# A change to a kernel

A Trainium2 kernel in raw Bass. Each change is traced through the code before it is run; then its result is given, and at the end why.

## The inputs

From the reference program:

~~~python
kernel_name = 'mk_metaformer_d1_conv_nchw128_r2_2fcd9e'
~~~

The reference program's inputs, by name, type and shape:

~~~text
x: float32 [4, 64, 32, 32]
L0_conv_offset_w: float32 [18, 64, 3, 3]
L0_conv_offset_b: float32 [18]
L0_conv_mask_w: float32 [9, 64, 3, 3]
L0_conv_mask_b: float32 [9]
L0_conv_weight: float32 [64, 64, 3, 3]
L0_conv_bn_gamma: float32 [64]
L0_conv_bn_beta: float32 [64]
L0_conv_bn_mean: float32 [64]
L0_conv_bn_var: float32 [64]
L0_ffn_sigma: float32 [16]
L0_ffn_phi: float32 [2048, 16]
L0_ffn_M_u: float32 [4, 3, 64, 64]
L0_ffn_M_phi_plus: float32 [4, 16, 64, 64]
L0_ffn_M_phi_minus: float32 [4, 16, 64, 64]
L0_ffn_log_weights: float32 [4]
L0_ffn_gumbel: float32 [4]
~~~

## The kernel

This version passes the check below. Parts that the changes do not touch are left out, as marked.

~~~python
import numpy as np
import concourse.bass as bass
from concourse import mybir
from contextlib import ExitStack
F32, F16, I32 = mybir.dt.float32, mybir.dt.float16, mybir.dt.int32
ALU, ACT, AX = mybir.AluOpType, mybir.ActivationFunctionType, mybir.AxisListType
P = 128
B, C, H, W = 4, 64, 32, 32
T = H * W
BP = B // 2
NJ = T // (2 * P)
NQ = BP * NJ
NR = 2 * NQ
BLK = 4
TAPS = 9
NOFF = 3 * TAPS
# ... lines 17 to 22 stand in the diff
BRANCHES = 4
HLEN = HALF + 2
HPAD = P + 2
HROW = HPAD + HALF + 2
START = 2
LN1_EPS, LN2_EPS, BN_EPS = 1e-6, 1e-5, 1e-5
# ... lines 29 to 32 left out
TAP_HALVES = (range(0, 5), range(5, 9))
# ... lines 34 to 36 left out
def metaformer_kernel(nc, x, offset_w, offset_b, mask_w, mask_b, weight, gamma, beta, mean, var,
                      sigma, phi, m_u, m_plus, m_minus, log_weights, gumbel, ident_in, grid_in, first_row_in, out):
    ctx = ExitStack()
    with ctx:
        def sb(name, shape, dt=F32):
            return ctx.enter_context(nc.sbuf_tensor(name, shape, dt))
        def sem(name):
            return ctx.enter_context(nc.semaphore(name))
        def dram(name, shape, dt=F32):
# ... lines 46 to 60 stand in the diff
        w_scaled = sb("w_scaled", [C, TAPS * C])
        w_main = sb("w_main", [P, 5, C])
        bn_col = sb("bn_col", [C, 2])
        bn_row = sb("bn_row", [P, 4, C])
        x_tok = sb("x_tok", [P, NQ, 2, 2, C])
        stat = sb("stat", [P, 6, 16])
        offs = sb("offs", [P, NQ, BLK, NOFF])
        mask = sb("mask", [P, NQ, BLK, TAPS])
        pos = sb("pos", [P, BLK, TAPS, 2])
        pos_i = sb("pos_i", [P, BLK, TAPS, 2], I32)
        corner = sb("corner", [P, BLK, TAPS, 2])
        frac = sb("frac", [P, BLK, TAPS, 2])
        anti = sb("anti", [P, BLK, TAPS, 2])
        my = sb("my", [P, 2, BLK, TAPS])
        idx_f = sb("idx_f", [P, BLK, TAPS])
        idx = sb("idx", [P, 2, BLK, TAPS], I32)
        G = sb("G", [P, BLK, TAPS, ROW])
        V = sb("V", [P, 2, TAPS * C])
        vT = sb("vT", [P, 2, 5, P])
# ... lines 80 to 94 left out
        mu_raw = sb("mu_raw", [C, BRANCHES, 3 * C])
# ... lines 96 to 99 left out
        filt = sb("filt", [P, K * 2 * HLEN])
        filt_h = filt[:].bitcast(F16).rearrange("s (k p h c) -> s k p h c", k=K, p=2, h=2)
        mixw = sb("mixw", [P, 4, 2, K * C])
        mixw_flat = mixw[:].rearrange("c s p k -> c (s p k)")
# ... lines 104 to 106 left out
        n_pad = n_pad_flat.rearrange("c (b y x) -> c b y x", b=BP, y=PH)
        off_ch = filt[:, late + 6408:late + 7432].rearrange("n (b s) -> n b s", b=2)
        w_raw = filt[0:C, late + 7432:late + 8008]
        x_ch = mixw_flat[:, 0:BP * T].rearrange("c (b t) -> c b t", b=BP)
# ... lines 111 to 126 stand in the diff
        s_x = [sem(f"s_x{i}") for i in range(BP)]
# ... lines 128 to 135 stand in the diff
        woff_ready, woff_turned, woff_copied = sem("woff_ready"), sem("woff_turned"), sem("woff_copied")
        w_ready, w_turned, w_copied = sem("w_ready"), sem("w_turned"), sem("w_copied")
        phi_turned, f_rows_ready, f_rows_stored = sem("phi_turned"), sem("f_rows_ready"), sem("f_rows_stored")
        diag_ready, f_scale_ready, f_scale_done = sem("diag_ready"), sem("f_scale_ready"), sem("f_scale_done")
        w_diag_ready, mats_summed, mu_summed = sem("w_diag_ready"), sem("mats_summed"), sem("mu_summed")
        mats_ready, mu_ready, uT_zeroed = sem("mats_ready"), sem("mu_ready"), sem("uT_zeroed")
        off_done, off_laid, off_turned, off_copied, mask_exp = (
            sem(n) for n in ("off_done", "off_laid", "off_turned", "off_copied", "mask_exp"))
        br_ready, br_exp = sem("br_ready"), sem("br_exp")
        idx_ready = sem("idx_ready")
        gathered = [sem(f"gathered{i}") for i in range(BLK)]
        v_ready = [sem(f"v_ready{i}") for i in range(2)]
        val_copied, y_done, y_exp, y_used, u_ready = (
            sem(n) for n in ("val_copied", "y_done", "y_exp", "y_used", "u_ready"))
        val_turned, y_convolved, y_copied = sem("val_turned"), sem("y_convolved"), sem("y_copied")
        u_turned, u_copied = sem("u_turned"), sem("u_copied")
        filt_loaded = [sem(f"filt_loaded{k}") for k in range(K)]
        conv_done = [sem(f"conv_done{i}") for i in range(2)]
        conv_copied = [sem(f"conv_copied{i}") for i in range(2)]
        pass_mixed, mixed_copied, pass_turned = sem("pass_mixed"), sem("mixed_copied"), sem("pass_turned")
        out_copied, out_stored = sem("out_copied"), [sem(f"out_stored{i}") for i in range(2)]
        dve_step = sem("dve_step")
        pool_marks, pe_marks, dve_marks, act_marks = (sem(f"{n}_marks") for n in ("pool", "pe", "dve", "act"))
# ... lines 159 to 174 stand in the diff
            sp.dma_start(first_row[:], first_row_in).then_inc(s_const, 16)
            sp.dma_start(off_bias[:, 0:2 * TAPS], ap(offset_b, 0, [[0, P], [1, 2 * TAPS]])).then_inc(s_const, 16)
# ... lines 177 to 220 stand in the diff
        def _(pool):
# ... lines 222 to 237 stand in the diff
        def _(dve):
            steps = [0]
            def link(ins):
                steps[0] += 1
                ins.then_inc(dve_step, 1)
                dve.wait_ge(dve_step, steps[0])
            def rsqrt(y, v, t):
                link(dve.tensor_scalar(t.bitcast(I32), v.bitcast(I32), 1, None, ALU.logical_shift_right))
                link(dve.tensor_scalar(y.bitcast(I32), t.bitcast(I32), -1.0, RSQRT_SEED, ALU.mult, ALU.add))
                for _ in range(3):
                    link(dve.scalar_tensor_tensor(t, y, -0.5, y, ALU.mult, ALU.mult))
                    link(dve.tensor_tensor(t, t, v, ALU.mult))
                    link(dve.scalar_tensor_tensor(y, t, 1.5, y, ALU.add, ALU.mult))
            for s in (*v_ready, y_used):
# ... lines 252 to 317 stand in the diff
                link(dve.tensor_tensor(br[:, 2, :], br[:, 0, :], br[:, 1, :], ALU.add))
                link(dve.tensor_reduce(br[:, 3, 0:1], br[:, 2, :], AX.X, ALU.max))
                dve.tensor_scalar(br[:, 4, :], br[:, 2, :], br[:, 3, 0:1], None, ALU.subtract).then_inc(br_ready, 1)
                for r in range(BRANCHES):
                    dve.memset(br[:, 8, r:r + 1], float(BRANCHES - r))
            def branch_weights():
# ... lines 324 to 348 left out
            def main_weights():
                dve.wait_ge(s_bn, 16 * 6)
                bn = bn_row[C:C + 1]
                tmp = expo[C:C + 1]
                link(dve.tensor_scalar(bn[:, 3, :], bn[:, 3, :], BN_EPS, None, ALU.add))
                rsqrt(tmp[:, 0, :], bn[:, 3, :], tmp[:, 1, :])
                link(dve.tensor_tensor(bn[:, 0, :], bn[:, 0, :], tmp[:, 0, :], ALU.mult))
                link(dve.tensor_tensor(bn[:, 2, :], bn[:, 2, :], bn[:, 0, :], ALU.mult))
                dve.tensor_tensor(w_main[C:C + 1, 4, :], bn[:, 1, :], bn[:, 2, :], ALU.subtract).then_inc(w_ready, 1)
                dve.wait_ge(s_w, 16)
                link(dve.tensor_scalar(bn_col[:, 1:2], bn_col[:, 1:2], BN_EPS, None, ALU.add))
                rsqrt(st2[0:C, 0, 0:1], bn_col[:, 1:2], st2[0:C, 1, 0:1])
                link(dve.tensor_tensor(bn_col[:, 0:1], bn_col[:, 0:1], st2[0:C, 0, 0:1], ALU.mult))
                dve.tensor_scalar(w_scaled[:].rearrange("o (t c) -> o t c", t=TAPS),
                                  w_raw.rearrange("o (c t) -> o t c", t=TAPS), bn_col[:, 0:1], None, ALU.mult
                                  ).then_inc(w_ready, 1)
# ... lines 365 to 379 left out
            def weigh(q, p, b2):
                k = 2 * p + b2
                dve.wait_ge(gathered[k], 16 * TAPS * (q + 1))
                g = G[:, k].rearrange("s t (n c) -> s (t n) c", c=C)
                w = wts[:, q % 2, k].rearrange("s t n -> s (t n)").unsqueeze(2).broadcast_to([P, 4 * TAPS, C])
                link(dve.tensor_tensor(g, g, w, ALU.mult))
                link(dve.tensor_tensor(G[:, k, :, 0:2 * C], G[:, k, :, 0:2 * C], G[:, k, :, 2 * C:4 * C], ALU.add))
                if b2 == 0:
                    dve.wait_ge(val_turned, START + 2 * q + p)
                dve.tensor_tensor(V[:, b2].rearrange("s (t c) -> s t c", c=C), G[:, k, :, 0:C], G[:, k, :, C:2 * C], ALU.add
                                  ).then_inc(v_ready[b2], 1)
# ... lines 391 to 399 left out
            def normalise(q, p):
# ... lines 401 to 411 left out
                dve.wait_ge(u_turned, START + r)
                link(dve.tensor_tensor(u, cen[:],
                                       st2[:, 4, :].unsqueeze(2).broadcast_to([P, 2, C]), ALU.mult))
                link(dve.tensor_scalar(hi, u, U_SCALE, None, ALU.mult))
                dve.scalar_tensor_tensor(lo, u, U_SCALE, hi, ALU.mult, ALU.subtract).then_inc(u_ready, 1)
# ... lines 417 to 455 stand in the diff
                if q + 1 < NQ:
                    weigh(q + 1, 0, 0)
                finish(q, 1)
                if q + 1 < NQ:
                    weigh(q + 1, 0, 1)
        @block.scalar
        def _(act):
            for i, v in enumerate((sigma, log_weights, gumbel)):
                dst = sig[:, 0, :] if i == 0 else br[:, i - 1, :]
                act.dma_start(dst, ap(v, 0, [[0, P], [1, K if i == 0 else BRANCHES]])).then_inc(s_small, 16)
            act.dma_start(w_raw, ap(weight, 0, [[C * TAPS, C], [1, C * TAPS]])).then_inc(s_w, 16)
            for i, v in enumerate((gamma, var)):
                act.dma_start(bn_col[:, i:i + 1], ap(v, 0, [[1, C], [1, 1]])).then_inc(s_bn, 16)
            for i, v in enumerate((gamma, beta, mean, var)):
                act.dma_start(bn_row[C:C + 1, i, :], ap(v, 0, [[C, 1], [1, C]])).then_inc(s_bn, 16)
            for s in (u_copied, *conv_copied):
# ... lines 472 to 521 stand in the diff
            def copy_values(r):
                act.wait_ge(val_turned, START + r + 1)
                for b2 in range(2):
                    act.copy(vT[:, b2, 0:4, :], val_ps[b2][:].rearrange("k (m s) -> k m s", m=4))
                act.copy(vT[0:C, :, 4, :], tail_ps[0:C, 0:256].rearrange("k (b s) -> k b s", b=2)).then_inc(val_copied, 1)
            def copy_convolved(r):
                act.wait_ge(y_convolved, r + 1)
                act.copy(y_chan[:], y_chan_ps).then_inc(y_copied, 1)
            def exp_y(r):
                act.wait_ge(y_done, r + 1)
                act.wait_ge(y_used, START + r)
                act.activation(expo[:], y_ps.rearrange("s (b c) -> s b c", b=2), ACT.Exp, scale=-1.0).then_inc(y_exp, 1)
            def copy_tokens(r):
                q, p = divmod(r, 2)
                act.wait_ge(u_turned, START + r + 1)
                act.copy(uT[:, p, q // NJ, 1 + P * (q % NJ):1 + P * (q % NJ) + P],
                         tok_ps[(q + p) % 2]).then_inc(u_copied, 1)
            copy_values(0)
# ... lines 540 to 550 stand in the diff
                    act.wait_ge(conv_done[b2], K * n + k + 1)
                    act.activation(u_conv[:, k % 2, b2], conv_ps[b2][:, 0:2 * P].rearrange("c (p a) -> c p a", p=2), ACT.Copy,
                                   scale=f_scale[:, k:k + 1]).then_inc(conv_copied[b2], 1)
# ... lines 554 to 562 left out
            for n in range(NQ):
# ... lines 564 to 582 left out
                act.copy(mixed[:], acc_ps[n % 2][:, 0:2 * P].rearrange("e (b a) -> e b a", b=2)).then_inc(mixed_copied, 1)
            store_pass(NQ - 1)
            for stored in out_stored:
                act.wait_ge(stored, 16 * NQ // 2)
        @block.tensor
        def _(pe):
# ... lines 589 to 603 stand in the diff
                                    ident[0:NOFF, 0:NOFF])
            last.then_inc(woff_turned, 1)
            pe.wait_ge(s_phi, 16)
            for par in range(2):
                for j in range(NJ):
                    last = pe.transpose(val_ps[par][0:K, P * j:P * j + P], phi_sb[:, j, par, :], ident)
            last.then_inc(phi_turned, 1)
# ... lines 611 to 668 stand in the diff
                        rows = slice(C * kh, C * kh + C)
                        b = 2 * p + kh
                        if r:
# ... lines 672 to 674 left out
                        pe.matmul(bank[b][:], w_diag[rows, r, 1 + p, :], m_raw[rows, r, 1],
                                  start=False, stop=(r == BRANCHES - 1), skip_group_check=True).then_inc(mats_summed, 1)
                if r:
# ... lines 678 to 686 stand in the diff
                rows = min(P, (TAPS - 2 * m) * C)
# ... lines 688 to 693 stand in the diff
                    pe.wait_ge(v_ready[b2], START + r + 1)
                pe.wait_ge(y_used, START + r)
                for b2 in range(2):
                    for m in range(4):
                        pe.transpose(val_ps[b2][:, P * m:P * m + P], V[:, b2, P * m:P * m + P], ident)
                    last = pe.transpose(tail_ps[0:C, P * b2:P * b2 + P], V[:, b2, 4 * P:4 * P + C], ident)
                last.then_inc(val_turned, 1)
            def convolve_values(r):
                pe.wait_ge(val_copied, r + 1)
                pe.sem_inc(pe_marks, 1)
                for m in range(5):
                    rows = min(P, (TAPS - 2 * m) * C + 1)
                    for b2 in range(2):
                        last = pe.matmul(y_chan_ps[C * b2:C * b2 + C, :], w_main[0:rows, m, :], vT[0:rows, b2, m, :],
                                         start=(m == 0), stop=(m == 4))
                last.then_inc(y_convolved, 1)
            def turn_convolved(r):
                pe.wait_ge(y_copied, r + 1)
                pe.transpose(y_ps, y_chan[:], ident).then_inc(y_done, 1)
            def turn_tokens(r):
                pe.wait_ge(u_ready, r + 1)
                pe.wait_ge(u_copied, START + r)
# ... lines 716 to 728 stand in the diff
                    half = slice(C * p, C * p + C)
                    for b2 in range(2):
                        last = pe.matmul(acc_ps[n % 2][C * b2:C * b2 + C, 2 * P + P * p:3 * P + P * p], ident[:, half],
                                         mixed[:, b2, :], start=False, stop=False, skip_group_check=True)
                last.then_inc(pass_turned, 1)
            for n in range(NQ):
# ... lines 735 to 768 left out
                def add_lags():
# ... lines 770 to 772 left out
                    for lag in range(3):
                        (src, shift), (src1, shift1) = [((p - lag) % 2, (p - lag) // 2) for p in range(2)]
                        for s, a0, a1 in ranges:
                            for b2 in range(2):
                                half = slice(C * b2, C * b2 + C)
                                u = uT[half, src, bp, 1 + P * j + shift + a0:1 + P * j + shift + a1]
                                u = bass.AP(u.tensor, u.offset, [u.ap[0], [(src1 - src) * BP * (1 + HALF) + shift1 - shift, 2], u.ap[-1]])
# ... lines 780 to 785 stand in the diff
                    convolve(k)
                    if k == ODD_TOKENS_AT:
                        turn_tokens(2 * n + 1)
# ... lines 789 to 814 left out
def constants():
    s = P - 1 - np.arange(P)
    grid = np.zeros((P, 2 * NJ, NOFF), np.float32)
    for j in range(NJ):
        for p in range(2):
# ... lines 820 to 826 stand in the diff
    import concourse.bacc as _bacc
    from concourse import mybir as _mybir
    from concourse.bass_utils import run_bass_kernel_spmd as _run
# ... lines 830 to 839 left out
~~~

## The check

Each version is built for the chip and then run in the instruction-level simulator with its race detector on. The run must end, and the outputs must be finite and agree with the reference within bounds. A version can fail by a data race, a semaphore race, a deadlock, NaN or inf, wrong values, a read of memory that it has not written, or a refusal by the build. The simulator fills memory that was never written with NaN and refuses most reads of bytes that still belong to an earlier tile.

## Change 1, to the kernel above

~~~diff
--- before.py
+++ after.py
@@ -17,6 +17,7 @@
 NCH = 32
 ROW = 4 * C
 SIDE = H + 1
+IMAGE = SIDE * W + 1
 PH, PW = H + 2, W + 2
 K = 16
 HALF = T // 2
@@ -46,15 +47,15 @@
             return nc.dram_tensor(name, shape, dt, kind="Internal").ap()
         def ap(a, offset, dims):
             return bass.AP(a.tensor, offset, dims)
-        padded = dram("padded", [B, PH, PW, C])
-        table = [dram(f"corner_table{i}", [2 * SIDE * SIDE, ROW]) for i in range(BP)]
+        table = [dram(f"corner_table{i}", [2 * IMAGE + 1, 2 * C]) for i in range(BP)]
+        corners = [t for t in table]
         hankel = dram("filter_rows", [K, 4, HROW], F16)
         ident_swap = sb("ident_swap", [P, 3, P])
         ident, swap = ident_swap[:, 0, :], ident_swap[:, 1, :]
         fold = ident_swap[:, 2, 0:C]
         grid = sb("grid", [P, 8, NOFF])
         first_row = sb("first_row", [P, BLK])
-        zeros = sb("zeros", [P, PW * C // 16])
+        zeros = sb("zeros", [C, 2 * C])
         ones = sb("ones", [K, P])
         off_bias = sb("off_bias", [P, NOFF])
         w_off = sb("w_off", [P, TAPS, NCH])
@@ -111,16 +112,17 @@
         x_rev = mixw_flat[:, BP * T:2 * BP * T].rearrange("c (b t) -> c b t", b=BP)
         w_off_dup = mixw_flat[0:NOFF, 4096:5248].rearrange("o (t h c) -> o t h c", t=TAPS, h=2)
         w_off_raw = mixw_flat[0:NOFF, 5248:5824]
-        f_rows = mixw_flat[0:K, 5824:5824 + 2 * HROW].bitcast(F16).rearrange("k (p h c) -> k p h c", p=2, h=2)
-        phi_sb = mixw_flat[:, 7112:7240].rearrange("s (j p k) -> s j p k", j=NJ, p=2)
+        centred, squared = filt[:, 0:16 * C], filt[:, 16 * C:32 * C]
+        f_rows = filt[0:K, 2048:2048 + 2 * HROW].bitcast(F16).rearrange("k (p h c) -> k p h c", p=2, h=2)
+        phi_sb = filt[:, 3400:3528].rearrange("s (j p k) -> s j p k", j=NJ, p=2)
         n_uT = sb("n_uT", [P, 2 * BP * (1 + HALF)])
         n_tok = n_uT[:, 0:NQ * 4 * C].rearrange("s (q b p c) -> s q b p c", q=NQ, b=2, p=2)
         uT = n_uT[:].rearrange("c (p b a) -> c p b a", p=2, b=BP)
         bank = [ctx.enter_context(nc.psum_tensor(f"bank{i}", [P, 512], F32)) for i in range(8)]
         conv_ps, acc_ps = bank[0:2], bank[2:4]
         val_ps, tail_ps = bank[4:6], bank[6]
-        off_bank = (bank[7], bank[4])
-        scale_ps = bank[5]
+        off_bank = ((bank[7], bank[3]), (bank[2], bank[3]))
+        scale_ps = bank[2]
         wts = bank[7][:, 0:2 * BLK * TAPS * 4].rearrange("s (z k t n) -> s z k t n", z=2, k=BLK, t=TAPS)
         tok_ps = [a[:, 256:256 + P] for a in acc_ps]
         y_ps, y_chan_ps = tail_ps[:, 256:256 + 2 * C], tail_ps[:, 384:384 + P]
@@ -128,8 +130,8 @@
         s_ident, s_const, s_woff, s_w, s_bn, s_phi, s_mats, s_small = (
             sem(n) for n in ("s_ident", "s_const", "s_woff", "s_w", "s_bn", "s_phi", "s_mats", "s_small"))
         ones_ready = sem("ones_ready")
-        zeroed, border_stored, padded_stored = sem("zeroed"), sem("border_stored"), [sem(f"padded_stored{i}") for i in range(BP)]
-        table_stored = [sem(f"table_stored{i}") for i in range(BP)]
+        zeroed, border_stored = sem("zeroed"), sem("border_stored")
+        table_stored = [[sem(f"table_stored{i}{j}") for j in range(2)] for i in range(BP)]
         x_reversed = sem("x_reversed")
         x_turned, x_copied, n_ready, n_turned, n_copied = (
             sem(n) for n in ("x_turned", "x_copied", "n_ready", "n_turned", "n_copied"))
@@ -159,16 +161,21 @@
         N_SMALL = 3
         N_MATS = 5 * BRANCHES
         block = ctx.enter_context(nc.Block())
-        def load_matrices(engine, i, m):
-            for r in range(BRANCHES):
+        def load_matrices(engine, i, m, branches):
+            for r in branches:
                 for kh in range(2):
                     engine.dma_start(m_raw[C * kh:C * kh + C, r, i, :].rearrange("d (k e) -> d k e", k=8),
                                      ap(m, (r * K + 8 * kh) * C * C, [[C, C], [C * C, 8], [1, C]])).then_inc(s_mats, 16)
+        def store_image(engine, bp, b2, cy):
+            engine.wait_ge(n_ready, b2 + 1 if bp == 0 else 3)
+            for x1 in range(2):
+                first = 1 + b2 * IMAGE + (H - 8 * NJ + 1 - cy) * W + x1
+                engine.dma_start(ap(table[bp], first * 2 * C + cy * C, [[4 * C, P], [8 * W * 2 * C, NJ], [1, C]]),
+                                 n_tok[:, NJ * bp:NJ * bp + NJ, b2, x1, :]).then_inc(table_stored[bp][b2], 16)
         @block.sync
         def _(sp):
+            sp.dma_start(x_ch[:, 0, :], ap(x, 0, [[T, P], [1, T]])).then_inc(s_x[0], 16)
             sp.dma_start(ident_swap[:], ident_in).then_inc(s_ident, 16)
-            for bp in range(BP):
-                sp.dma_start(x_ch[:, bp, :], ap(x, bp * 2 * C * T, [[T, P], [1, T]])).then_inc(s_x[bp], 16)
             sp.dma_start(w_off_raw[0:2 * TAPS, :], ap(offset_w, 0, [[C * TAPS, 2 * TAPS], [1, C * TAPS]])).then_inc(s_woff, 16)
             sp.dma_start(w_off_raw[2 * TAPS:NOFF, :], ap(mask_w, 0, [[C * TAPS, TAPS], [1, C * TAPS]])).then_inc(s_woff, 16)
             sp.dma_start(grid[:], grid_in).then_inc(s_const, 16)
@@ -177,44 +184,35 @@
             sp.dma_start(off_bias[:, 2 * TAPS:NOFF], ap(mask_b, 0, [[0, P], [1, TAPS]])).then_inc(s_const, 16)
             sp.dma_start(phi_sb, ap(phi, 0, [[2 * K, P], [2 * P * K, NJ], [1, 2 * K]]).rearrange("s j (p k) -> s j p k", p=2)
                          ).then_inc(s_phi, 16)
+            sp.dma_start(x_ch[:, 1, :], ap(x, 2 * C * T, [[T, P], [1, T]])).then_inc(s_x[1], 16)
             sp.wait_ge(zeroed, 1)
-            edge = PW * C
-            for b in range(B):
-                for r in (0, PH - 1):
-                    sp.dma_start(ap(padded, (b * PH + r) * edge, [[edge // 16, 16], [1, edge // 16]]),
-                                 zeros[0:16, :]).then_inc(border_stored, 16)
-            for col in (0, PW - 1):
-                sp.dma_start(ap(padded, edge + col * C, [[PH * edge, B], [edge, H], [1, C]]),
-                             zeros[:, 0:C]).then_inc(border_stored, 16)
-            load_matrices(sp, 0, m_plus)
-            sp.wait_ge(border_stored, 16 * (2 * B + 2))
-            def store_table(bp):
-                sp.wait_ge(n_ready, bp + 1)
-                for j in range(NJ):
-                    for b2 in range(2):
-                        b = 2 * bp + b2
-                        dst = ap(padded, ((b * PH + 1 + H - 8 * (j + 1)) * PW + 1) * C, [[edge, 8], [2 * C, 16], [1, 2 * C]])
-                        sp.dma_start(dst, n_tok[:, 4 * bp + j, b2].rearrange("s p c -> s (p c)")).then_inc(padded_stored[bp], 16)
-                sp.wait_ge(padded_stored[bp], 16 * 2 * NJ)
-                for b2 in range(2):
-                    for cy in range(2):
-                        sp.dma_start(ap(table[bp], b2 * SIDE * SIDE * ROW + cy * 2 * C, [[SIDE * ROW, SIDE], [ROW, SIDE], [1, 2 * C]]),
-                                     ap(padded, ((2 * bp + b2) * PH + cy) * edge, [[edge, SIDE], [C, SIDE], [1, 2 * C]])
-                                     ).then_inc(table_stored[bp], 16)
+            for bp in range(BP):
+                for first in (2 * C, 2 * C * (1 + H * W) + C):
+                    sp.dma_start(ap(table[bp], first, [[IMAGE * 2 * C, 2], [2 * C, W], [1, C]]), zeros[:, 0:C]
+                                 ).then_inc(border_stored, 16)
+                sp.dma_start(ap(table[bp], 0, [[IMAGE * 2 * C, 3], [1, 2 * C]]), zeros[0:3, :]).then_inc(border_stored, 16)
+            load_matrices(sp, 0, m_plus, range(BRANCHES))
+            store_image(sp, 0, 0, 0)
+            store_image(sp, 0, 1, 0)
+            load_matrices(sp, 1, m_minus, range(2, BRANCHES))
+            for r in range(BRANCHES):
+                sp.dma_start(mu_raw[:, r, :].rearrange("d (i e) -> d i e", i=3),
+                             ap(m_u, r * 3 * C * C, [[C, C], [C * C, 3], [1, C]])).then_inc(s_mats, 16)
+            for b2 in range(2):
+                for cy in range(2):
+                    store_image(sp, 1, b2, cy)
             def load_filters(ks):
                 for k in ks:
                     sp.dma_start(filt_h[:, k].rearrange("s p h c -> s (p h) c"),
                                  ap(hankel, k * 4 * HROW + HPAD - 2 - (P - 1), [[1, P], [HROW, 4], [1, HLEN]])
                                  ).then_inc(filt_loaded[k], 16)
-            store_table(0)
             sp.wait_ge(f_rows_ready, 1)
             sp.dma_start(ap(hankel, 0, [[4 * HROW, K], [1, 4 * HROW]]), f_rows.rearrange("k p h c -> k (p h c)")
                          ).then_inc(f_rows_stored, 16)
             sp.wait_ge(f_rows_stored, 16)
             load_filters(range(8))
-            store_table(1)
             sp.wait_ge(mats_summed, 4 * BRANCHES)
-            sp.wait_ge(off_turned, BP)
+            sp.wait_ge(off_turned, 2 * BP)
             sp.wait_ge(w_ready, 2)
             load_filters(range(8, K))
         @block.gpsimd
@@ -222,16 +220,20 @@
             pool.memset(zeros[:], 0.0).then_inc(zeroed, 1)
             pool.memset(n_pad_flat, 0.0)
             pool.memset(w_off[:], 0.0).then_inc(zeroed, 1)
+            pool.wait_ge(border_stored, 16 * 3 * BP)
             for bp in range(BP):
-                pool.wait_ge(table_stored[bp], 16 * 4)
                 for q in range(4 * bp, 4 * bp + 4):
-                    pool.wait_ge(idx_ready, q + 1)
+                    if q:
+                        pool.wait_ge(idx_ready, q + 2)
                     for k in range(BLK):
                         pool.wait_ge(v_ready[k % 2], START + 2 * q + k // 2 - 1)
-                        pool.sem_inc(pool_marks, 1)
+                        if q == 0 and k < 2:
+                            pool.wait_ge(idx_ready, k + 1)
+                        if q % NJ == 0 and k < 2:
+                            pool.wait_ge(table_stored[bp][k], 16 * 4)
                         for tap in range(TAPS):
                             pool.indirect_dma_start(
-                                G[:, k, tap, :], None, table[bp],
+                                G[:, k, tap, :], None, corners[bp],
                                 bass.IndirectOffsetOnAxis(ap=idx[:, q % 2, k, tap:tap + 1], axis=0)
                             ).then_inc(gathered[k], 16)
         @block.vector
@@ -252,66 +254,73 @@
                 dve.sem_inc(s, START)
             dve.memset(ones[:], 1.0).then_inc(ones_ready, 1)
             dve.memset(f_rows, 0.0)
-            for bp in range(BP):
+            def reverse_pixels(bp):
                 dve.wait_ge(s_x[bp], 16)
                 dve.tensor_copy(x_rev[:, bp, :], x_ch[:, bp, ::-1]).then_inc(x_reversed, 1)
+            reverse_pixels(0)
             dve.wait_ge(s_woff, 32)
             raw = w_off_raw.rearrange("o (c t) -> o t c", t=TAPS)
             dve.tensor_copy(w_off_dup[:, :, 0, :], raw)
             dve.tensor_copy(w_off_dup[:, :, 1, :], raw).then_inc(woff_ready, 1)
-            def normalise_pixels(bp):
-                qs = slice(4 * bp, 4 * bp + 4)
-                xs = x_tok[:, qs].rearrange("s q p b c -> s (q p b) c")
-                ns = n_tok[:, qs, :, ::-1].rearrange("s q b p c -> s q p b c")
-                tmp = V[:].rearrange("s b n -> s (b n)")[:, 0:16 * C].rearrange("s (g c) -> s g c", c=C)
-                cent = vT[:].rearrange("s b m n -> s (b m n)")[:, 0:16 * C].rearrange("s (g c) -> s g c", c=C)
+            def normalise_pixels(bp, b2s):
+                g = 8 * len(b2s)
+                images = slice(b2s[0], b2s[-1] + 1)
+                at = slice(8 * b2s[0], 8 * b2s[0] + g)
+                qs = slice(NJ * bp, NJ * bp + NJ)
+                xs = x_tok[:, qs, :, images].rearrange("s q p b c -> s (q p) b c")
+                cent = centred[:, C * 8 * b2s[0]:C * (8 * b2s[0] + g)].rearrange("s (g b c) -> s g b c", g=8, c=C)
+                tmp = squared[:, C * 8 * b2s[0]:C * (8 * b2s[0] + g)].rearrange("s (g b c) -> s g b c", g=8, c=C)
+                st = [stat[:, i, at].rearrange("s (g b) -> s g b", g=8) for i in range(6)]
+                shape = [P, 8, len(b2s), C]
                 dve.wait_ge(x_copied, 2 * (bp + 1))
-                link(dve.tensor_reduce(stat[:, 0, :], xs, AX.X, ALU.add))
-                link(dve.tensor_scalar(stat[:, 1, :], stat[:, 0, :], 1.0 / C, None, ALU.mult))
-                link(dve.tensor_tensor(cent, xs, stat[:, 1, :].unsqueeze(2).broadcast_to([P, 16, C]), ALU.subtract))
+                link(dve.tensor_reduce(st[0], xs, AX.X, ALU.add))
+                link(dve.tensor_scalar(st[1], st[0], 1.0 / C, None, ALU.mult))
+                link(dve.tensor_tensor(cent, xs, st[1].unsqueeze(3).broadcast_to(shape), ALU.subtract))
                 link(dve.tensor_tensor(tmp, cent, cent, ALU.mult))
-                link(dve.tensor_reduce(stat[:, 2, :], tmp, AX.X, ALU.add))
-                link(dve.tensor_scalar(stat[:, 3, :], stat[:, 2, :], 1.0 / C, LN1_EPS, ALU.mult, ALU.add))
-                rsqrt(stat[:, 4, :], stat[:, 3, :], stat[:, 5, :])
-                c5 = cent.rearrange("s (q p b) c -> s q p b c", q=4, p=2)
-                r5 = stat[:, 4, :].rearrange("s (q p b) -> s q p b", q=4, p=2)
-                for p in range(2):
-                    last = dve.tensor_tensor(n_tok[:, qs, :, 1 - p, :], c5[:, :, p], r5[:, :, p].unsqueeze(3).broadcast_to([P, 4, 2, C]), ALU.mult)
+                link(dve.tensor_reduce(st[2], tmp, AX.X, ALU.add))
+                link(dve.tensor_scalar(st[3], st[2], 1.0 / C, LN1_EPS, ALU.mult, ALU.add))
+                rsqrt(stat[:, 4, at], stat[:, 3, at], stat[:, 5, at])
+                for b2 in b2s:
+                    for p in range(2):
+                        last = dve.tensor_tensor(n_tok[:, qs, b2, 1 - p, :][:, ::-1],
+                                                 cent.rearrange("s (q p) b c -> s q p b c", p=2)[:, :, p, b2 - b2s[0]],
+                                                 st[4].rearrange("s (q p) b -> s q p b", p=2)[:, :, p, b2 - b2s[0]].unsqueeze(2).broadcast_to([P, NJ, C]),
+                                                 ALU.mult)
                 last.then_inc(n_ready, 1)
-            def offsets(bp):
-                dve.wait_ge(off_turned, bp + 1)
-                for b2 in range(2):
-                    dst = offs[:, 4 * bp:4 * bp + 4, b2::2, :].rearrange("s (g j) p n -> s g (j p) n", g=2)
-                    src = off_bank[bp][:, 256 * b2:256 * b2 + 256].rearrange("s (m g n) -> s g m n", m=4, g=2)
-                    last = dve.tensor_tensor(dst, grid[:].rearrange("s (g m) n -> s g m n", g=2), src[:, :, :, 0:NOFF], ALU.subtract)
-                last.then_inc(off_copied, 1)
-                dve.wait_ge(off_copied, bp + 1)
+            def offsets(bp, b2):
+                dve.wait_ge(off_turned, 2 * bp + b2 + 1)
+                dst = offs[:, 4 * bp:4 * bp + 4, b2::2, :].rearrange("s (g j) p n -> s g (j p) n", g=2)
+                src = off_bank[bp][b2][:, 0:256].rearrange("s (m g n) -> s g m n", m=4, g=2)
+                dve.tensor_tensor(dst, grid[:].rearrange("s (g m) n -> s g m n", g=2), src[:, :, :, 0:NOFF], ALU.subtract).then_inc(off_copied, 1)
+                dve.wait_ge(off_copied, 2 * bp + b2 + 1)
             def masks(bp):
                 m = mask[:, 4 * bp:4 * bp + 4].rearrange("s q k t -> s (q k t)")
                 dve.wait_ge(mask_exp, bp + 1)
                 link(dve.tensor_scalar(m, m, 1.0, None, ALU.add))
                 link(dve.reciprocal(m, m))
-            def positions(q, masks=None):
-                slot = q % 2
-                o, mk = offs[:, q], mask[:, q]
-                pk = pos[:].rearrange("s k t a -> s k (t a)")
-                link(dve.tensor_scalar(pk, o[:, :, 0:2 * TAPS], 0.0, float(H + 1), ALU.max, ALU.min))
-                link(dve.tensor_copy(pos_i[:], pos[:]))
-                link(dve.tensor_tensor(corner[:], pos_i[:], pos[:], ALU.is_gt))
-                link(dve.tensor_tensor(corner[:], pos_i[:], corner[:], ALU.subtract))
-                link(dve.tensor_scalar(corner[:], corner[:], float(H), None, ALU.min))
-                dve.tensor_tensor(frac[:], pos[:], corner[:], ALU.subtract)
-                link(dve.scalar_tensor_tensor(idx_f[:], corner[:, :, :, 0], float(SIDE), corner[:, :, :, 1], ALU.mult, ALU.add))
-                dve.tensor_tensor(idx[:, slot], idx_f[:], first_row[:].unsqueeze(2).broadcast_to([P, BLK, TAPS]), ALU.add
+            def positions(q, ks=slice(0, BLK)):
+                o = offs[:, q, ks, 0:2 * TAPS].rearrange("s k (t a) -> s k t a", a=2)
+                n = o.shape[1]
+                at, at_i, low = pos[:, ks], pos_i[:, ks], corner[:, ks]
+                link(dve.tensor_scalar(at, o, 0.0, float(H + 1), ALU.max, ALU.min))
+                link(dve.tensor_copy(at_i, at))
+                link(dve.tensor_tensor(low, at_i, at, ALU.is_gt))
+                link(dve.tensor_tensor(low, at_i, low, ALU.subtract))
+                link(dve.tensor_scalar(low, low, float(H), None, ALU.min))
+                dve.tensor_tensor(frac[:, ks], at, low, ALU.subtract)
+                link(dve.scalar_tensor_tensor(idx_f[:, ks], low[:, :, :, 0], float(W), low[:, :, :, 1], ALU.mult, ALU.add))
+                dve.tensor_tensor(idx[:, q % 2, ks], idx_f[:, ks], first_row[:, ks].unsqueeze(2).broadcast_to([P, n, TAPS]), ALU.add
                                   ).then_inc(idx_ready, 1)
-                if masks:
-                    masks()
+            def weights(q):
+                slot, mk = q % 2, mask[:, q]
                 link(dve.tensor_scalar(anti[:], frac[:], -1.0, 1.0, ALU.mult, ALU.add))
+                dve.scalar_tensor_tensor(anti[:, :, :, 1], corner[:, :, :, 1], 0.5, anti[:, :, :, 1], ALU.is_gt, ALU.mult)
+                dve.scalar_tensor_tensor(frac[:, :, :, 1], corner[:, :, :, 1], W - 0.5, frac[:, :, :, 1], ALU.is_lt, ALU.mult)
                 dve.tensor_tensor(my[:, 0], mk, anti[:, :, :, 0], ALU.mult)
                 link(dve.tensor_tensor(my[:, 1], mk, frac[:, :, :, 0], ALU.mult))
                 for cy in range(2):
-                    dve.tensor_tensor(wts[:, slot, :, :, 2 * cy], my[:, cy], anti[:, :, :, 1], ALU.mult)
-                    last = dve.tensor_tensor(wts[:, slot, :, :, 2 * cy + 1], my[:, cy], frac[:, :, :, 1], ALU.mult)
+                    dve.tensor_tensor(wts[:, slot, :, :, cy], my[:, cy], anti[:, :, :, 1], ALU.mult)
+                    last = dve.tensor_tensor(wts[:, slot, :, :, 2 + cy], my[:, cy], frac[:, :, :, 1], ALU.mult)
                 link(last)
             def branch_logits():
                 dve.wait_ge(s_small, 16 * N_SMALL)
@@ -417,39 +426,49 @@
             def finish(q, p):
                 activate(q, p)
                 normalise(q, p)
+            normalise_pixels(0, (0,))
+            normalise_pixels(0, (1,))
+            reverse_pixels(1)
             dve.wait_ge(s_const, 64)
             link(dve.tensor_tensor(grid[:], grid[:], off_bias[:].unsqueeze(1).broadcast_to([P, 8, NOFF]), ALU.subtract))
-            normalise_pixels(0)
             branch_logits()
+            offsets(0, 0)
+            positions(0, slice(0, BLK, 2))
+            branch_weights()
+            offsets(0, 1)
+            positions(0, slice(1, BLK, 2))
+            masks(0)
+            weights(0)
+            positions(1)
+            weights(1)
+            normalise_pixels(1, (0, 1))
+            weigh(0, 0, 0)
+            main_weights()
+            weigh(0, 0, 1)
             filter_rows()
+            offsets(1, 0)
+            offsets(1, 1)
+            dve.wait_ge(n_ready, 3)
+            dve.memset(vT[C:C + 1, :, 4, :], 1.0).then_inc(ones_ready, 1)
+            weigh(0, 1, 0)
+            finish(0, 0)
+            weigh(0, 1, 1)
             spectrum_scales()
-            offsets(0)
-            positions(0, lambda: masks(0))
-            branch_weights()
-            normalise_pixels(1)
-            dve.wait_ge(n_ready, BP)
-            dve.memset(vT[C:C + 1, :, 4, :], 1.0).then_inc(ones_ready, 1)
-            main_weights()
-            weigh(0, 0, 0)
-            offsets(1)
-            positions(1)
-            weigh(0, 0, 1)
-            dve.wait_ge(n_turned, 4)
-            dve.wait_ge(padded_stored[1], 16 * 2 * NJ)
-            dve.memset(uT[:, :, :, 0:1], 0.0).then_inc(uT_zeroed, 1)
             dve.wait_ge(f_scale_ready, 1)
             dve.scalar_tensor_tensor(f_scale[:], scale_ps[:, 0:K], 1.0 / U_SCALE, sig[:, 3, :], ALU.mult, ALU.mult
                                      ).then_inc(f_scale_done, 1)
-            weigh(0, 1, 0)
-            finish(0, 0)
-            weigh(0, 1, 1)
+            dve.wait_ge(n_turned, 8)
+            for b2 in range(2):
+                dve.wait_ge(table_stored[1][b2], 16 * 4)
+            dve.memset(uT[:, :, :, 0:1], 0.0).then_inc(uT_zeroed, 1)
+            finish(0, 1)
             masks(1)
             weigh(1, 0, 0)
-            finish(0, 1)
             weigh(1, 0, 1)
             for q in range(1, NQ):
                 if q + 1 < NQ:
                     positions(q + 1)
+                    weights(q + 1)
                 weigh(q, 1, 0)
                 finish(q, 0)
                 weigh(q, 1, 1)
@@ -472,50 +491,54 @@
                 act.sem_inc(s, START)
             act.wait_ge(ones_ready, 1)
             act.activation(f_max[:, 0:1], ones[:, 0:1], ACT.Exp)
-            for g in range(4):
-                bp, jj = divmod(g, 2)
-                act.wait_ge(x_turned, g + 1)
-                act.copy(x_tok[:, 4 * bp + 2 * jj:4 * bp + 2 * jj + 2].rearrange("s q p b c -> s (q p b c)"),
-                         bank[g][:]).then_inc(x_copied, 1)
+            def copy_pixels(bp):
+                for jj in range(2):
+                    act.wait_ge(x_turned, 2 * bp + jj + 1)
+                    act.copy(x_tok[:, 4 * bp + 2 * jj:4 * bp + 2 * jj + 2].rearrange("s q p b c -> s (q p b c)"),
+                             bank[jj][:]).then_inc(x_copied, 1)
+            copy_pixels(0)
             act.wait_ge(woff_turned, 1)
             act.wait_ge(zeroed, 2)
             act.copy(w_off[:, :, 0:NOFF], bank[6][:, 0:TAPS * NOFF].rearrange("c (t n) -> c t n", t=TAPS)).then_inc(woff_copied, 1)
-            load_matrices(act, 1, m_minus)
-            for r in range(BRANCHES):
-                act.dma_start(mu_raw[:, r, :].rearrange("d (i e) -> d i e", i=3),
-                              ap(m_u, r * 3 * C * C, [[C, C], [C * C, 3], [1, C]])).then_inc(s_mats, 16)
-            def lay_out_normalised(bp):
+            load_matrices(act, 1, m_minus, range(2))
+            store_image(act, 0, 0, 1)
+            def lay_out_normalised(bp, b2):
+                half = slice(C * b2, C * b2 + C)
                 for jj in range(2):
-                    act.wait_ge(n_turned, 2 * bp + jj + 1)
+                    act.wait_ge(n_turned, 2 * (2 * bp + b2) + jj + 1)
                     for p in range(2):
-                        last = act.copy(n_pad[:, bp, 17 - 16 * jj:33 - 16 * jj, 2 - p:2 - p + W - 1:2],
-                                        bank[2 + jj][:, 256 * p:256 * p + 256].rearrange("c (y x) -> c y x", x=16))
+                        last = act.copy(n_pad[half, bp, 17 - 16 * jj:33 - 16 * jj, 2 - p:2 - p + W - 1:2],
+                                        bank[2 + jj][half, 256 * p:256 * p + 256].rearrange("c (y x) -> c y x", x=16))
                     last.then_inc(n_copied, 1)
-            def lay_out_offsets(bp):
-                act.wait_ge(off_done, bp + 1)
+            def lay_out_offsets(bp, b2):
+                act.wait_ge(off_done, 2 * bp + b2 + 1)
                 if bp:
-                    act.wait_ge(off_turned, bp)
-                act.copy(off_ch[:, 0, :], bank[0][:])
-                act.copy(off_ch[:, 1, :], bank[1][:]).then_inc(off_laid, 1)
+                    act.wait_ge(off_turned, b2 + 1)
+                act.copy(off_ch[:, b2, :], bank[b2][:]).then_inc(off_laid, 1)
             def exp_masks(bp):
-                act.wait_ge(off_copied, bp + 1)
+                act.wait_ge(off_copied, 2 * (bp + 1))
                 qs = slice(4 * bp, 4 * bp + 4)
                 act.activation(mask[:, qs].rearrange("s q k t -> s (q k) t"),
                                offs[:, qs].rearrange("s q k n -> s (q k) n")[:, :, 2 * TAPS:NOFF], ACT.Exp).then_inc(mask_exp, 1)
-            lay_out_normalised(0)
+            lay_out_normalised(0, 0)
+            lay_out_offsets(0, 0)
+            store_image(act, 0, 1, 1)
+            lay_out_normalised(0, 1)
             act.wait_ge(br_ready, 1)
             act.activation(br[:, 5, :], br[:, 4, :], ACT.Exp, accum_out=br[:, 3, 1:2]).then_inc(br_exp, 1)
-            lay_out_offsets(0)
+            lay_out_offsets(0, 1)
             exp_masks(0)
-            act.wait_ge(f_rows_stored, 16)
+            copy_pixels(1)
             for r in range(BRANCHES):
                 for b in range(4):
                     act.wait_ge(mats_summed, 4 * r + b + 1)
                     act.copy(mixw[:, 3 - r, b // 2, 512 * (b % 2):512 * (b % 2) + 512], bank[b][:]).then_inc(mats_ready, 1)
                 act.wait_ge(mu_summed, r + 1)
                 act.copy(mu[:, 3 - r].rearrange("d i e -> d (i e)"), bank[6][:, 0:3 * C]).then_inc(mu_ready, 1)
-            lay_out_normalised(1)
-            lay_out_offsets(1)
+            for b2 in range(2):
+                lay_out_normalised(1, b2)
+            for b2 in range(2):
+                lay_out_offsets(1, b2)
             act.wait_ge(w_turned, 1)
             act.copy(w_main[:, 0:4, :], bank[6][:, 0:4 * C].rearrange("k (t o) -> k t o", t=4))
             act.copy(w_main[0:C, 4, :], bank[6][0:C, 4 * C:5 * C]).then_inc(w_copied, 1)
@@ -540,11 +563,11 @@
             copy_convolved(0)
             exp_y(0)
             exp_masks(1)
-            act.wait_ge(uT_zeroed, 1)
-            copy_tokens(0)
             copy_values(1)
             copy_convolved(1)
             exp_y(1)
+            act.wait_ge(uT_zeroed, 1)
+            copy_tokens(0)
             act.wait_ge(f_scale_done, 1)
             def copy_products(n, k):
                 for b2 in range(2):
@@ -589,15 +612,17 @@
             for s in (val_turned, u_turned):
                 pe.sem_inc(s, START)
             pe.wait_ge(s_ident, 16)
-            for g in range(4):
-                bp, jj = divmod(g, 2)
-                if jj == 0:
-                    pe.wait_ge(x_reversed, bp + 1)
-                for j2 in range(2):
-                    for p in range(2):
-                        t = T - 255 - 256 * (2 * jj + j2) - p
-                        last = pe.transpose(bank[g][:, P * (2 * j2 + p):P * (2 * j2 + p) + P], x_rev[:, bp, t:t + 255:2], ident)
-                last.then_inc(x_turned, 1)
+            def turn_pixels(bp):
+                pe.wait_ge(x_reversed, bp + 1)
+                if bp:
+                    pe.wait_ge(off_laid, 2)
+                for jj in range(2):
+                    for j2 in range(2):
+                        for p in range(2):
+                            t = T - 255 - 256 * (2 * jj + j2) - p
+                            last = pe.transpose(bank[jj][:, P * (2 * j2 + p):P * (2 * j2 + p) + P], x_rev[:, bp, t:t + 255:2], ident)
+                    last.then_inc(x_turned, 1)
+            turn_pixels(0)
             pe.wait_ge(woff_ready, 1)
             for t in range(TAPS):
                 last = pe.transpose(bank[6][:, NOFF * t:NOFF * t + NOFF], w_off_dup[:, t].rearrange("o h c -> o (h c)"),
@@ -611,58 +636,53 @@
             def keep_warm(n):
                 for _ in range(n):
                     pe.matmul(bank[6][:, 0:3 * P], ident, ident_swap[:].rearrange("s m c -> s (m c)"), start=True, stop=True)
-            def turn_normalised(bp):
-                pe.wait_ge(n_ready, bp + 1)
-                pe.wait_ge(x_copied, 4)
+            def turn_normalised(bp, b2):
+                pe.wait_ge(n_ready, b2 + 1 if bp == 0 else 3)
                 if bp:
                     pe.wait_ge(mats_ready, 4 * BRANCHES)
                 for jj in range(2):
                     for j2 in range(2):
                         for p in range(2):
-                            for b2 in range(2):
-                                last = pe.matmul(bank[2 + jj][C * b2:C * b2 + C, 256 * p + P * (1 - j2):256 * p + P * (1 - j2) + P],
-                                                 n_tok[:, 4 * bp + 2 * jj + j2, b2, 1 - p, :], ident, start=True, stop=True)
+                            last = pe.matmul(bank[2 + jj][C * b2:C * b2 + C, 256 * p + P * (1 - j2):256 * p + P * (1 - j2) + P],
+                                             n_tok[:, NJ * bp + NJ - 1 - 2 * jj - j2, b2, 1 - p, :], ident, start=True, stop=True)
                     last.then_inc(n_turned, 1)
-            def convolve_offsets(bp):
-                pe.wait_ge(n_copied, 2 * (bp + 1))
-                if bp:
-                    pe.wait_ge(off_laid, bp)
-                pe.wait_ge(woff_copied, 1)
+            def convolve_offsets(bp, b2):
+                half = slice(C * b2, C * b2 + C)
+                pe.wait_ge(n_copied, 2 * (2 * bp + b2 + 1))
                 for t in range(len(TAP_HALVES[0])):
-                    for b2 in range(2):
-                        for tg in range(2):
-                            if t == len(TAP_HALVES[tg]):
-                                continue
-                            tap = TAP_HALVES[tg][t]
-                            dy, dx = divmod(tap, 3)
-                            for jj in range(2):
-                                half = slice(C * b2, C * b2 + C)
-                                y0, x0 = 18 - 16 * jj - dy, 2 - dx
-                                a = n_pad[half, bp, y0:y0 + 16, x0:x0 + W - 1:2]
-                                a = bass.AP(a.tensor, a.offset, [a.ap[0], [1, 2], *a.ap[1:]])
-                                group = NCH * (2 * tg + jj)
-                                last = pe.matmul(bank[b2][group:group + NCH, :], w_off[half, tap, :], a,
-                                                 start=(t == 0), stop=(tap == TAP_HALVES[tg][-1]))
+                    for tg in range(2):
+                        if t == len(TAP_HALVES[tg]):
+                            continue
+                        tap = TAP_HALVES[tg][t]
+                        dy, dx = divmod(tap, 3)
+                        for jj in range(2):
+                            y0, x0 = 18 - 16 * jj - dy, 2 - dx
+                            a = n_pad[half, bp, y0:y0 + 16, x0:x0 + W - 1:2]
+                            a = bass.AP(a.tensor, a.offset, [a.ap[0], [1, 2], *a.ap[1:]])
+                            group = NCH * (2 * tg + jj)
+                            last = pe.matmul(bank[b2][group:group + NCH, :], w_off[half, tap, :], a,
+                                             start=(t == 0), stop=(tap == TAP_HALVES[tg][-1]))
                 last.then_inc(off_done, 1)
-            def turn_offsets(bp):
-                pe.wait_ge(off_laid, bp + 1)
-                if bp:
-                    pe.wait_ge(off_copied, bp)
-                for b2 in range(2):
-                    for j2 in range(2):
-                        for p in range(2):
-                            col = 64 * (4 * b2 + 2 * j2 + p)
-                            src = 256 * (1 - p) + P * (1 - j2)
-                            last = pe.matmul(off_bank[bp][:, col:col + 64], off_ch[:, b2, src:src + P], fold, start=True, stop=True)
+            def turn_offsets(bp, b2):
+                pe.wait_ge(off_laid, 2 * bp + b2 + 1)
+                for j2 in range(2):
+                    for p in range(2):
+                        col = 64 * (2 * j2 + p)
+                        src = 256 * (1 - p) + P * (1 - j2)
+                        last = pe.matmul(off_bank[bp][b2][:, col:col + 64], off_ch[:, b2, src:src + P], fold, start=True, stop=True)
                 last.then_inc(off_turned, 1)
             pe.wait_ge(woff_copied, 1)
             keep_warm(WARM_UP)
-            turn_normalised(0)
-            keep_warm(1)
-            convolve_offsets(0)
-            turn_offsets(0)
+            for b2 in range(2):
+                turn_normalised(0, b2)
+                keep_warm(1)
+                convolve_offsets(0, b2)
+                turn_offsets(0, b2)
+            turn_pixels(1)
             pe.wait_ge(w_diag_ready, 1)
             pe.wait_ge(s_mats, 16 * N_MATS)
+            pe.wait_ge(x_copied, 4)
+            pe.wait_ge(off_copied, 2)
             for r in range(BRANCHES):
                 for p in range(2):
                     for kh in range(2):
@@ -678,9 +698,12 @@
                     pe.wait_ge(mu_ready, r)
                 pe.matmul(bank[6][:, 0:3 * C], w_diag[0:C, r, 0, :], mu_raw[:, r, :], start=(r == 0),
                           stop=(r == BRANCHES - 1), skip_group_check=True).then_inc(mu_summed, 1)
-            turn_normalised(1)
-            convolve_offsets(1)
-            turn_offsets(1)
+            for b2 in range(2):
+                turn_normalised(1, b2)
+            for b2 in range(2):
+                convolve_offsets(1, b2)
+            for b2 in range(2):
+                turn_offsets(1, b2)
             pe.wait_ge(w_ready, 2)
             pe.wait_ge(mu_ready, BRANCHES)
             for m in range(5):
@@ -688,6 +711,7 @@
                 last = pe.transpose(bank[6][0:rows, C * m:C * m + C], w_scaled[:, P * m:P * m + rows], ident[0:C, 0:C])
             last.then_inc(w_turned, 1)
             pe.wait_ge(diag_ready, 1)
+            pe.wait_ge(off_copied, 2 * BP)
             pe.matmul(scale_ps[:, 0:K], ones[:], f_diag[:], start=True, stop=True).then_inc(f_scale_ready, 1)
             def turn_values(r):
                 for b2 in range(2):
@@ -716,13 +740,12 @@
                 pe.matmul(tok_ps[(r + 1) // 2 % 2], u_tok[:], swap, start=True, stop=True).then_inc(u_turned, 1)
             pe.wait_ge(w_copied, 1)
             pe.wait_ge(ones_ready, 2)
-            pe.wait_ge(f_scale_done, 1)
             for r in range(2):
                 turn_values(r)
                 convolve_values(r)
                 turn_convolved(r)
-                if r == 0:
-                    turn_tokens(r)
+            pe.wait_ge(f_scale_done, 1)
+            turn_tokens(0)
             def turn_pass(n):
                 pe.wait_ge(mixed_copied, n + 1)
                 for p in range(2):
@@ -780,6 +803,7 @@
                                 pe.matmul(acc[half, 2 * P:4 * P].rearrange("e (p a) -> e p a", p=2)[:, :, a0:a1], mu[half, s, lag, :], u,
                                           start=False, stop=False, skip_group_check=True)
                 pe.wait_ge(u_ready, 2 * n + 1)
+                pe.wait_ge(u_copied, START + 2 * n + 1)
                 pe.matmul(acc[:, 2 * P:3 * P], x_tok[:, n, 0].rearrange("s b c -> s (b c)"), swap,
                           start=True, stop=False, skip_group_check=True)
                 for k in range(K):
@@ -820,7 +844,7 @@
             for t in range(TAPS):
                 grid[:, 2 * j + p, 2 * t] = H + 1 - (8 * j + s // 16 + t // 3)
                 grid[:, 2 * j + p, 2 * t + 1] = W + 1 - (2 * (s % 16) + p + t % 3)
-    first = np.array([k % 2 * SIDE * SIDE for k in range(BLK)], np.float32)
+    first = np.array([k % 2 * IMAGE for k in range(BLK)], np.float32)
     return {"ident": np.stack([np.eye(P), np.eye(P)[::-1], np.tile(np.eye(C), (2, 2))], 1).astype(np.float32), "grid": grid, "first_row": np.tile(first, (P, 1))}
 def kernel(**inputs):
     import numpy as _np
~~~

### Trace

1. Hunks in order.
 - Constants and DRAM: `IMAGE`=33*32+1=1057; `table` becomes [2115, 128]; `corners` is added, `padded` dropped, `zeros` becomes [64,128].
 - Aliases: `centred`, `squared`, `f_rows`, `phi_sb` move into `filt`. `off_bank` becomes banks 7,3 / 2,3; `scale_ps` becomes bank 2.
 - Semaphores: `table_stored[bp][b2]`; `padded_stored` is gone.
 - SP: `store_image`, borders, split matrix loads.
 - Pool: new waits, source `corners[bp]`.
 - DVE: per-image normalise and offsets, `positions`/`weights` split, new order.
 - ACT and PE: per-image layout, pixel turns for bp 1 later, `f_scale_done` and `u_copied` waits.
 - Host: `first` uses IMAGE.

2. Does every table byte get written? A pixel (y,x) goes to row 1+b2*1057+(y+1-cy)*32+x, half cy. In `store_image`, s steps 4C elements = 2 rows, and j steps 8W rows. For cy=0 corner rows 1..32 are filled; for cy=1 rows 0..31. The two border copies start at 2C (row 1, half 0) and 2C*(1+1024)+C (row 1025, half 1), 32 rows in each of 2 images. The 3-row copy zeroes rows 0, 1057 and 2114. All 2115 rows are covered and no two writes overlap. `zeros[:, 0:C]` holds 64*64 elements, equal to 2*32*64.

3. Is the order of pixels right? `n_tok[:, qs, b2, 1 - p, :][:, ::-1]` reverses j, so slot j' holds q=3-j'. The old store put q=j at image row 32-8(j+1), which is 8*j'; the new stride `8 * W * 2 * C` does the same. PE reads `NJ * bp + NJ - 1 - 2 * jj - j2`, the same reversal. This closes.

4. Index range and weights: corner is at most (32,32), so idx is at most 1057+1056=2113. A 4C read covers rows 2113 and 2114, the last. Row idx holds cy 0,1 at x and row idx+1 at x+1, which gives weight slots cy and 2+cy; `weights` writes exactly those. At x corner 0, row idx is the preceding row's last pixel; `ALU.is_gt` zeroes its weight. At x corner 32, `W - 0.5, ..., ALU.is_lt` zeroes the wrapped x+1. The bytes are finite, so no NaN enters.

5. Is the gather operand legal? `G[:, k, tap, :]` takes 256 elements per partition, while `corners[bp]` has rows of 128, and `corners = [t for t in table]` does not widen them. With a row coefficient of 128 and a transfer length set by the destination, rows idx and idx+1 arrive contiguously, as step 4 needs. If the builder compares row widths, it refuses the call. The Trainium skill does not say which, and no printed line decides it. An AP with declared row width 256 could have scaled indices by 256, so the 128-wide shape is consistent with the intended addressing. This remains a risk.

6. Store counts: each (bp,b2) gets cy=0 and cy=1, two DMAs each, so 64 = `16 * 4`. For bp 0 SP stores cy=0 and ACT cy=1. Borders are 3*2=6 DMAs, and Pool waits 96. `n_ready` reaches 1, 2, then 3, matching `b2 + 1 if bp == 0 else 3`. `s_mats` gets 8+8+4=20 DMAs = `N_MATS`.

7. Pool and indices: `positions(0, even)` makes idx_ready 1 for k 0,2; the odd call makes 2. At q=0 Pool waits k+1 for k 0,1; k=2,3 follow. q=1 waits 3, supplied by `positions(1)`; q=7 waits 9. Slot 0 is rewritten by `positions(2)` only after weigh(0,*) waited for every q=0 gather.

8. DVE hazards in `weights`: the in-place `anti` and `frac` updates are unlinked, but the next two ops read only component 0. `link(... my[:, 1] ...)` then waits on a later op of the FIFO queue before component 1 is read. `frac` from `positions` precedes the linked `idx_f` op. `corner` is rewritten only after weights' final link. The slices have at most three free dims.

9. `filt` aliasing: centred 0:1024, squared 1024:2048, f_rows 2048:3336 (HROW=644), phi 3400:3528, all below the first-eight-filters end, 8*2*514=8224. `load_filters(range(8))` follows `f_rows_stored`, itself after `filter_rows`, which DVE runs after `normalise_pixels(1, (0, 1))`. The body of `filter_rows` is left out. `late` is also unseen; the slices ending at late+8008 in 16448 columns allow 8224.

10. `mixw` aliasing: f_rows and phi left it, so the removed ACT wait on `f_rows_stored` has nothing to protect. x_rev is still read by `turn_pixels(1)`, which precedes the matrix matmuls on PE; MATMULs complete in program order, so `mats_summed` covers it.

11. Banks 0 and 1: `turn_pixels(1)` waits `off_laid` 2, so ACT has read both. The matrix sums wait x_copied 4. Banks 2 and 3: `turn_offsets(0,1)` writes bank 3 after n_copied 4; matrix sums wait off_copied 2. `turn_normalised(1,*)` waits mats_ready 16, `turn_offsets(1,0)` comes after n_copied 8, and scale waits off_copied 4. Bank 7 receives offsets once, read by `offsets(0, 0)` before `weights(0)`.

12. Can ACT reading half 0 of bank 2 collide with PE writing half 1 in `turn_normalised(1,1)`? The halves are partitions 0-63 and 64-127, so different quadrants. The Trainium skill's PSUM page measured different quadrants of one bank as clean, and `first_mm` clears only written quadrants.

13. First-half deadlock search. ACT's br exp follows `lay_out_normalised(0, 1)`, which needs n_turned 4, thus n_ready 2; DVE gives that before `branch_weights`. `masks(0)` needs exp_masks(0), which needs off_copied 2, before it in DVE. `normalise_pixels(1)` needs x_copied 4: x_reversed 2 came earlier, and PE needs off_laid 2, met. Then n_ready 3 frees `turn_normalised(1)`, which needs mats_ready from an already issued `branch_weights`.

14. Second half: `weigh(0,1,0)` waits val_turned START+1. PE reaches `turn_values(0)` only after `diag_ready`, w_copied and ones_ready 2. ones_ready 2 and w_ready 2 come earlier on DVE. Does `diag_ready` come from `spectrum_scales()`, now after weigh(0,1,1)? If so, the two wait on each other for ever. The producer is left out; `filter_rows` may supply it, and the move of only `f_scale_done` past the value loop fits that.

15. Given that, `turn_values(1)` needs `y_used` from `finish(0,0)`, which precedes weigh(0,1,1). ACT does exp_y(1) before `uT_zeroed`. DVE then raises f_scale_done and uT_zeroed; PE's `turn_tokens(0)` waits u_ready 1 and gives u_turned START+1 for `finish(0,1)`. This chain ends. tok_ps[0] shares bank 2 with scale, but the f_scale_done wait is before it.

16. `uT` overlays `n_tok`: the memset waits n_turned 8 (2 per image, 4 images) and both table_stored[1]; bp 0 stores are covered through the gathers. Filters 8-15 wait off_turned 4 and w_ready 2. The new wait `u_copied, START + 2 * n + 1` guards tok_ps against x_tok's start=True; at n=0 it needs `copy_tokens(0)`, which precedes the product copies on ACT.

17. Weighing: addresses, counts and banks close. The riskiest access is the 256-wide gather from 128-wide rows, closed for bounds by the last zeroed row at 2*IMAGE but not for builder rules. Next is the unseen `diag_ready` producer. No certain fault stands, so the forecast is a pass with those two reservations.

Verdict before the run: it passes the check (chance of passing: 62 in 100).

### Result

The version passed the check. It also gave the right result on a Trainium2 chip.

## Why change 1 passed

A near version failed with a data race:

~~~text
PsumBankConflict: PSUM bank conflict (core 0): Activation READ(bank2) and the earlier PE WRITE(bank2) both use PSUM bank 2, partitions 0-31, and nothing orders them: the earlier instruction is PE instruction #250 and engine Activation is only synchronized with PE instructions through #249.
Prior Instruction I-3768 :  PE Matmult wait:S[u_ready]>=1 out=[dt.float32@bank2_set+256:[[512, 128], [1, 128]]] in=[dt.float32@ident_swap_set+128:[[384, 128], [1, 128]], dt.float32@x_tok_set:[[2048, 128], [1, 128]]] start_tensor_calc=True stop_tensor_calc=False tile_size=(128, 128) tile_position=(0, 0) 
[cut]
~~~

From that version to this one:

~~~diff
--- before.py
+++ after.py
@@ -804,4 +804,5 @@
                                           start=False, stop=False, skip_group_check=True)
                 pe.wait_ge(u_ready, 2 * n + 1)
+                pe.wait_ge(u_copied, START + 2 * n + 1)
                 pe.matmul(acc[:, 2 * P:3 * P], x_tok[:, n, 0].rearrange("s b c -> s (b c)"), swap,
                           start=True, stop=False, skip_group_check=True)
~~~

The easiest break is the token copy. The old ACT order ran `copy_tokens(0)` before `copy_values(1)`, so PE's wait on `val_copied` in `convolve_values(1)` also proved that the copy was done. The change moves the copy behind `exp_y(1)` and PE's `turn_tokens(0)` behind the r loop, so nothing that PE waits on covers it any more.

At n=0 the matmul of `x_tok[:, n, 0]` writes `acc[:, 2 * P:3 * P]`, columns 256 to 383 of bank 2. `tok_ps[0]` is the same columns. The line that keeps it right is `pe.wait_ge(u_copied, START + 2 * n + 1)`: `copy_tokens(2n)` must have finished.

The near version lacks only that line. Its message names PE write I-3768, `bank2_set+256` with `x_tok` as input, after a wait on `u_ready` alone, against an ACT read of bank 2. The read is `copy_tokens(0)`: the one line that removes the conflict waits on `u_copied`, which `copy_tokens` raises when its read is done. ACT is synchronised through #249, likely the `turn_tokens(0)` matmul, and #250 is this write. The rule comes from the message; the Trainium skill's PSUM page adds that two engines in one bank and quadrant at once raise an error on the chip.

The trace in hindsight. The forecast was right. Step 16 decided it: the `u_copied` wait "guards tok_ps against x_tok's start=True". It did not say that moving `copy_tokens(0)` is what made the wait necessary, and step 17 ranked the gather and `diag_ready` as riskier.

Recounted and correct: the last index 2113, 64 per table semaphore, 20 matrix DMAs, the `f_rows` end at 3336, and `idx_ready` 9 for the last q.

Step 5 was a guess about the builder, and steps 9 and 14 rested on left-out lines. The result settles that the 256-wide gather builds and gives right values, on the chip too, and that `diag_ready` does not close a cycle. It leaves unseen where `diag_ready` is raised.

To carry over. When a PSUM read is moved later on its engine, check whether a semaphore raised by a following instruction had been covering it for the next writer of that bank; if so, and the read now comes behind that instruction with nothing else that covers it, the writer needs a wait that covers the read.
